# A change to a kernel

A Trainium2 kernel in Tile for eight cores. Each change is traced through the code before it is run; then its result is given, and at the end why.

## The inputs

From the reference program:

~~~python
kernel_name = 'mk_seq_postln_d1_jaxref_r8_70a0e4'
~~~

The reference program's inputs, by name, type and shape, before any split over the cores:

~~~text
L0_attn_states: bfloat16 [8, 256, 128]
L0_attn_Wq: bfloat16 [128, 1024]
L0_attn_bq: bfloat16 [1024]
L0_attn_Wk: bfloat16 [128, 1024]
L0_attn_bk: bfloat16 [1024]
L0_attn_Wv: bfloat16 [128, 1024]
L0_attn_bv: bfloat16 [1024]
L0_attn_Wo: bfloat16 [1024, 128]
L0_attn_bo: bfloat16 [128]
L0_ffn_centroids: bfloat16 [8, 128]
L0_ffn_ln_g: bfloat16 [8, 128]
L0_ffn_ln_b: bfloat16 [8, 128]
L0_ffn_w1: bfloat16 [8, 512, 128]
L0_ffn_b1: bfloat16 [8, 512]
L0_ffn_w2: bfloat16 [8, 128, 512]
L0_ffn_b2: bfloat16 [8, 128]
~~~

## The kernel

This version passes the check below.

~~~python
from concourse import mybir
F32 = mybir.dt.float32
BF16 = mybir.dt.bfloat16
FP16 = mybir.dt.float16
U32 = mybir.dt.uint32
ALU = mybir.AluOpType
ACT = mybir.ActivationFunctionType
AX = mybir.AxisListType
ALL = [list(range(8))]
CORES = ("core_a", "core_b", "hbm")
EPS = 1e-5
def input_shard_spec():
    return {
        "L0_attn_states": (CORES, None, None),
        "L0_ffn_ln_g": (CORES, None),
        "L0_ffn_ln_b": (CORES, None),
        "L0_ffn_w1": (CORES, None, None),
        "L0_ffn_b1": (CORES, None),
        "L0_ffn_w2": (CORES, None, None),
    }
def kernel(tc, ins, outs):
    nc = tc.nc
    out = outs[0]
    V, S, G, T = nc.vector, nc.scalar, nc.gpsimd, nc.tensor
    with tc.sbuf_pool(name="const", bufs=1) as cp, \
         tc.sbuf_pool(name="work", bufs=2) as wp, \
         tc.psum_pool(name="bk", bufs=1) as bkp, \
         tc.manual_schedule():
        def bank(shape, dtype, name, tag):
            return bkp.tile(shape, dtype, name=name, tag=tag)
        x_sb = cp.tile([128, 2, 128], BF16, name="x_sb")
        nc.sync.dma_start(out=x_sb[:], in_=ins["L0_attn_states"][0].rearrange("(t p) d -> p t d", p=128))
        wqkv = [cp.tile([128, 1024], BF16, name="w" + n) for n in "qkv"]
        nc.scalar.dma_start(out=wqkv[0][:], in_=ins["L0_attn_Wq"][:, :])
        nc.sync.dma_start(out=wqkv[1][:], in_=ins["L0_attn_Wk"][:, :])
        nc.scalar.dma_start(out=wqkv[2][:], in_=ins["L0_attn_Wv"][:, :])
        w1n = cp.tile([128, 4, 128], BF16, name="w1n")
        nc.sync.dma_start(out=w1n[:], in_=ins["L0_ffn_w1"][0].rearrange("(p b) d -> p b d", b=4))
        gb = cp.tile([128, 128], BF16, name="gb")
        nc.sync.dma_start(out=gb[:], in_=ins["L0_ffn_ln_g"][0:1, :].to_broadcast([128, 128]))
        lb = cp.tile([128, 128], BF16, name="lb")
        nc.sync.dma_start(out=lb[:], in_=ins["L0_ffn_ln_b"][0:1, :].to_broadcast([128, 128]))
        w2n = cp.tile([128, 512], BF16, name="w2n")
        nc.sync.dma_start(out=w2n[:], in_=ins["L0_ffn_w2"][0])
        b1n = cp.tile([128, 4], BF16, name="b1n")
        nc.sync.dma_start(out=b1n[:], in_=ins["L0_ffn_b1"][0].rearrange("(p b) -> p b", b=4))
        cen = cp.tile([8, 128], BF16, name="cen")
        nc.sync.dma_start(out=cen[:], in_=ins["L0_ffn_centroids"][:, :])
        wo = cp.tile([128, 4, 2, 128], BF16, name="wo")
        nc.sync.dma_start(out=wo[:], in_=ins["L0_attn_Wo"].rearrange("(g i j) d -> i g j d", i=128, j=2))
        bo = cp.tile([1, 128], BF16, name="bo")
        nc.sync.dma_start(out=bo[:], in_=ins["L0_attn_bo"][:].unsqueeze(0))
        b2n = cp.tile([8, 128], BF16, name="b2n")
        nc.sync.dma_start(out=b2n[:], in_=ins["L0_ffn_b2"][:, :])
        brow = cp.tile([128, 128], BF16, name="brow")
        bvr = cp.tile([128, 512], BF16, name="bvr")
        def load_bias(g):
            nc.gpsimd.dma_start(out=brow[32 * g:32 * g + 4, :],
                                in_=ins["L0_attn_b" + "qk"[g // 2]][(g % 2) * 512:(g % 2) * 512 + 512].rearrange("(b p) -> b p", p=128))
        load_bias(0)
        load_bias(1)
        warm = cp.tile([128, 512], BF16, name="warm")
        V.memset(warm[:], 0.0)
        identf = cp.tile([128, 128], F32, name="identf")
        V.memset(identf[:], 0.0)
        selg = cp.tile([128, 4, 4], F32, name="selg")
        V.memset(selg[:], 0.0)
        G.affine_select(out=identf[:], in_=identf[:], compare_op=ALU.not_equal, fill=1.0, base=0,
                        pattern=[[-1, 128]], channel_multiplier=1)
        G.affine_select(out=selg[:], in_=selg[:], compare_op=ALU.not_equal, fill=1.0, base=0,
                        pattern=[[-32, 4], [-1, 4]], channel_multiplier=1)
        load_bias(2)
        load_bias(3)
        for g in range(2):
            nc.gpsimd.dma_start(out=bvr[32 * g:32 * g + 1, :], in_=ins["L0_attn_bv"][g * 512:(g + 1) * 512].unsqueeze(0))
        iota8 = cp.tile([128, 8], F32, name="iota8")
        G.iota(iota8[:], pattern=[[1, 8]], base=0, channel_multiplier=0, allow_small_or_imprecise_dtypes=True)
        tiny = cp.tile([128, 1], F32, name="tiny")
        V.memset(tiny[:], 0.0)
        S.activation(out=tiny[:], in_=tiny[:], func=ACT.Tanh)
        ones = cp.tile([128, 128], BF16, name="ones")
        V.memset(ones[:], 1.0)
        nhalf = cp.tile([128, 2], F32, name="nhalf")
        V.memset(nhalf[:], -0.5)
        vv = cp.tile([128, 2, 16, 66], FP16, name="vv")
        V.memset(vv[:, :, :, 64:66], 1.0)
        cmask = cp.tile([128, 2, 128], FP16, name="cmask")
        V.memset(cmask[:], 1.0)
        G.affine_select(out=cmask[:], in_=cmask[:], compare_op=ALU.is_ge, fill=0.0, base=0,
                        pattern=[[0, 2], [1, 128]], channel_multiplier=-1)
        identb = cp.tile([128, 128], BF16, name="identb")
        V.tensor_copy(identb[:], identf[:])
        sel4 = cp.tile([128, 4], F32, name="sel4")
        V.reduce_sum(sel4[:], selg[:].rearrange("p g b -> p b g"), axis=AX.X)
        sel = cp.tile([128, 4, 128], BF16, name="sel")
        V.tensor_copy(sel[:], sel4[:].unsqueeze(2).to_broadcast([128, 4, 128]))
        identh = cp.tile([128, 128], FP16, name="identh")
        def dummy(dst, n, cols=512):
            for _ in range(n):
                T.matmul(dst[:, 0:cols], lhsT=warm[:, 0:128], rhs=warm[:, 0:cols], start=True, stop=True)
        pw = bank([128, 512], F32, "pw", "ye")
        dummy(pw, 6)
        xT = cp.tile([128, 256], BF16, name="xT")
        for t in range(2):
            pst = bank([128, 128], BF16, "pst", ("av", "pt")[t])
            T.transpose(pst[:], x_sb[:, t, :], identb[:])
            V.tensor_copy(xT[:, t * 128:(t + 1) * 128], pst[:])
        V.tensor_copy(identh[:], identf[:])
        qT = cp.tile([128, 8, 256], FP16, name="qT")
        kT = cp.tile([128, 8, 256], FP16, name="kT")
        def tsl(t):
            return slice(t * 128, (t + 1) * 128)
        def proj_qk(t, i, tag):
            ps = bkp.tile([128, 8, 128], F32, name="ps", tag=tag)
            for h in range(2):
                g = i * 2 + h
                T.matmul(ps[:, h * 4:h * 4 + 4, :], lhsT=brow[32 * g:32 * g + 4, :], rhs=sel[32 * g:32 * g + 4, :, :],
                         start=True, stop=False)
            for b in range(8):
                T.matmul(ps[:, b, :], lhsT=wqkv[i][:, b * 128:(b + 1) * 128], rhs=xT[:, tsl(t)],
                         start=False, stop=(b % 4 == 3))
            S.activation(out=(qT, kT)[i][:, :, tsl(t)], in_=ps[:], func=ACT.Tanh)
        def proj_v(t, tag):
            ps = bkp.tile([128, 1024], F32, name="ps", tag=tag)
            for h in range(2):
                T.matmul(ps[:, h * 512:(h + 1) * 512], lhsT=ones[32 * h:32 * h + 1, :], rhs=bvr[32 * h:32 * h + 1, :], start=True, stop=False)
            for h in range(2):
                T.matmul(ps[:, h * 512:(h + 1) * 512], lhsT=xT[:, tsl(t)], rhs=wqkv[2][:, h * 512:(h + 1) * 512], start=False, stop=True)
            S.activation(out=vv[:, t, :, 0:64], in_=ps[:].rearrange("p (h d) -> p h d", d=64), func=ACT.Tanh)
        cT = cp.tile([128, 8], F32, name="cT")
        def prep_centroids():
            cs = cp.tile([8, 1], F32, name="cs")
            V.reduce_sum(cs[:], cen[:], axis=AX.X)
            V.tensor_scalar(out=cs[:], in0=cs[:], scalar1=1.0 / 128, scalar2=None, op0=ALU.mult)
            cc_ = cp.tile([8, 128], F32, name="cc_")
            V.tensor_scalar(out=cc_[:], in0=cen[:], scalar1=cs[:], scalar2=None, op0=ALU.subtract)
            return cc_
        def prep_centroids_T(cc_):
            pc = bank([128, 8], F32, "pc", "pt")
            T.transpose(pc[:], cc_[:], identf[0:8, 0:8])
            V.tensor_copy(cT[:], pc[:])
        mine = cp.tile([128, 1024], BF16, name="mine")
        wall = cp.tile([128, 8, 1024], BF16, name="wall")
        w1d = cp.tile([128, 4, 128], BF16, name="w1d")
        def expert_arith():
            gs = cp.tile([128, 128], F32, name="gs")
            V.tensor_scalar(out=gs[:], in0=gb[:], scalar1=(1.0 + EPS) ** -0.5, scalar2=None, op0=ALU.mult)
            tb = cp.tile([128, 4, 128], F32, name="tb")
            G.tensor_tensor(out=tb[:], in0=w1n[:], in1=lb[:].unsqueeze(1).to_broadcast([128, 4, 128]), op=ALU.mult)
            tg = cp.tile([128, 4, 128], F32, name="tg")
            V.tensor_tensor(out=tg[:], in0=w1n[:], in1=gs[:].unsqueeze(1).to_broadcast([128, 4, 128]), op=ALU.mult)
            V.tensor_tensor(out=w1d[:], in0=tg[:], in1=tg[:, :, 0:1].to_broadcast([128, 4, 128]), op=ALU.subtract)
            bsum = cp.tile([128, 4], F32, name="bsum")
            V.reduce_sum(bsum[:], tb[:], axis=AX.X)
            V.tensor_tensor(out=w1d[:, :, 0], in0=bsum[:], in1=b1n[:], op=ALU.add)
        def expert_T(src, o, tag):
            pt = bank([128, 512], BF16, "ptw", tag)
            for b in range(4):
                T.transpose(pt[:, b * 128:(b + 1) * 128], src[:, b, :], identb[:])
            V.tensor_copy(mine[:, o:o + 512], pt[:])
        def expert_send():
            with tc.collective(replica_groups=ALL, shared_outs=[wall[:]], sems=1) as cc:
                (recv,) = cc.sems
                inc = cc.remote_dma_broadcast_einops(wall[:], mine[:], remote_sem=recv, repeat="R p f -> S p R f")
                cc.wait_inc(recv, inc, acquire=[wall[:]])
        P, ctx, ctxT, PP = {}, {}, {}, {}
        for t in range(2):
            P[t] = cp.tile([128, 16, t + 1, 128], FP16, name=f"P{t}")
            ctx[t] = cp.tile([128, 16, 64], FP16, name=f"ctx{t}")
            ctxT[t] = cp.tile([128, 8, 128], FP16, name=f"ctxT{t}")
        rcall = cp.tile([128, 32], F32, name="rcall")
        def scores(t, c, tag):
            nk = t + 1
            ng = 8 // nk
            ps = bkp.tile([128, 2, ng // 2, nk, 128], F32, name="ps", tag=tag)
            for j in range(ng):
                h = c * ng + j
                pr = slice((h % 2) * 64, (h % 2) * 64 + 64)
                for k in range(nk):
                    T.matmul(ps[:, h % 2, j // 2, k, :], lhsT=kT[pr, h // 2, tsl(k)], rhs=qT[pr, h // 2, tsl(t)],
                             start=True, stop=True)
            return ps
        def exp(t, c, ps, lo, hi):
            ng = 8 // (t + 1)
            S.activation(out=P[t][:, c * ng + lo:c * ng + hi, :, :].rearrange("p (a b) k q -> p b a (k q)", b=2),
                         in_=ps[:, :, lo // 2:hi // 2].rearrange("p b a k q -> p b a (k q)"), func=ACT.Exp, scale=0.125)
        def mask4(t, g):
            dg = P[t][:, g * 4:g * 4 + 4, t, :]
            G.affine_select(out=dg, in_=dg, compare_op=ALU.is_ge, fill=0.0, base=0,
                            pattern=[[0, 4], [1, 128]], channel_multiplier=-1)
        def mask2(t, p):
            dg = P[t][:, p * 2:p * 2 + 2, t, :]
            V.tensor_tensor(out=dg, in0=dg, in1=cmask[:], op=ALU.mult)
        def av(t, h0, n):
            a = bank([128, n, 66], F32, "av", "av")
            for j in range(n):
                for k in range(t + 1):
                    T.matmul(a[:, j, 0:65], lhsT=P[t][:, h0 + j, k, :], rhs=vv[:, k, h0 + j, 0:65], start=(k == 0), stop=(k == t))
            return a
        def av_norm(t, h0, n, a):
            rc = rcall[:, t * 16 + h0:t * 16 + h0 + n]
            V.reciprocal(rc, a[:, :, 64])
            V.tensor_tensor(out=ctx[t][:, h0:h0 + n, :], in0=a[:, :, 0:64],
                            in1=rc.unsqueeze(2).to_broadcast([128, n, 64]), op=ALU.mult)
        def ctx_T(t, g):
            cv = ctx[t][:, g * 4:g * 4 + 4, :].rearrange("p h d -> p (h d)").rearrange("p (i j) -> p j i", j=2)
            pt = bank([128, 2, 128], FP16, "pt", "pt")
            for j in range(2):
                T.transpose(pt[:, j, :], cv[:, j, :], identh[:])
            V.tensor_copy(ctxT[t][:, g * 2:g * 2 + 2, :], pt[:])
        zt = {}
        def out_mm(t, po, g):
            if g == 0:
                T.matmul(po[:], lhsT=ones[0:1, :], rhs=bo[0:1, :], start=True, stop=False)
            for p in (g * 2, g * 2 + 1):
                T.matmul(po[:], lhsT=ctxT[t][:, p, :], rhs=wo[:, g, p % 2, :], start=False, stop=(p == 7))
        def out_z(t, po):
            zt[t] = z = wp.tile([128, 2, 128], F32, name="z", tag="z")
            S.activation(out=z[:, 0, :], in_=po[:], func=ACT.Tanh)
        def out_mmT(t, po):
            T.matmul(po[:], lhsT=bo[0:1, :], rhs=ones[0:1, :], start=True, stop=False)
            for p in range(8):
                T.matmul(po[:], lhsT=wo[:, p // 2, p % 2, :], rhs=ctxT[t][:, p, :], start=False, stop=(p == 7))
        def out_zT(t, po):
            z = zt[t]
            S.activation(out=z[:, 1, :], in_=po[:], func=ACT.Tanh)
            G.tensor_tensor(out=z[:, 1, :], in0=z[:, 1, :], in1=xT[:, tsl(t)], op=ALU.add)
        F = [dict() for _ in range(2)]
        final = [cp.tile([128, 128], BF16, name=f"final{t}") for t in range(2)]
        def stats(t):
            f = F[t]
            z = zt[t]
            V.tensor_tensor(out=z[:, 0, :], in0=z[:, 0, :], in1=x_sb[:, t, :], op=ALU.add)
            st = wp.tile([128, 6], F32, name="st", tag="st")
            V.bn_stats(st[:], z[:, 0, :])
            mv = f["mv"] = wp.tile([128, 2], F32, name="mv", tag="mv")
            V.bn_aggr(mv[:], st[:])
            r = f["r"] = wp.tile([128, 2], F32, name="r", tag="r")
            ve = wp.tile([128, 2], F32, name="ve", tag="ve")
            V.tensor_scalar(out=ve[:, 1:2], in0=mv[:, 1:2], scalar1=EPS * EPS / (1.0 + EPS), scalar2=None, op0=ALU.add)
            G.tensor_tensor(out=r[:, 1:2], in0=ve[:, 1:2], in1=nhalf[:, 1:2], op=ALU.pow)
            V.tensor_scalar(out=ve[:, 0:1], in0=mv[:, 1:2], scalar1=EPS, scalar2=None, op0=ALU.add)
            G.tensor_tensor(out=r[:, 0:1], in0=ve[:, 0:1], in1=nhalf[:, 0:1], op=ALU.pow)
            xh = f["xh"] = wp.tile([128, 128], FP16, name="xh", tag="xh")
            V.memset(xh[:, 0:1], 1.0)
        def xhat(t):
            f = F[t]
            V.tensor_scalar(out=f["xh"][:, 1:128], in0=zt[t][:, 0, 1:128], scalar1=f["mv"][:, 0:1], scalar2=f["r"][:, 1:2],
                            op0=ALU.subtract, op1=ALU.mult)
        def xhat_T(t):
            f = F[t]
            px = bank([128, 128], FP16, "px", "pt")
            T.transpose(px[:], f["xh"][:], identh[:])
            xhT = f["xhT"] = wp.tile([128, 128], FP16, name="xhT", tag="xhT")
            V.tensor_copy(xhT[:], px[:])
        def affinity(t):
            f = F[t]
            pa = bank([128, 8], F32, "pa", "pt")
            T.matmul(pa[:], lhsT=zt[t][:, 1, :], rhs=cT[:], start=True, stop=True)
            aff = wp.tile([128, 8], F32, name="aff", tag="aff")
            V.tensor_copy(aff[:], pa[:])
            mx = f["mx"] = wp.tile([128, 8], F32, name="mx", tag="mx")
            V.max(mx[:], aff[:])
            ix = wp.tile([128, 8], U32, name="ix", tag="ix")
            V.max_index(ix[:], mx[:], aff[:])
            mask = f["mask"] = wp.tile([128, 8], F32, name="mask", tag="mask")
            V.tensor_scalar(out=mask[:], in0=iota8[:], scalar1=ix[:, 0:1], scalar2=None, op0=ALU.is_equal)
        def alpha(t):
            f = F[t]
            r, mv = f["r"], f["mv"]
            al = f["al"] = wp.tile([128, 1], F32, name="al", tag="al")
            V.tensor_tensor(out=al[:], in0=f["mx"][:, 0:1], in1=r[:, 0:1], op=ALU.mult)
            S.activation(out=al[:], in_=al[:], func=ACT.Tanh, scale=0.5)
            V.tensor_scalar(out=al[:], in0=al[:], scalar1=0.5, scalar2=0.5, op0=ALU.mult, op1=ALU.add)
            am = f["am"] = wp.tile([128, 8], F32, name="am", tag="am")
            V.tensor_scalar(out=am[:], in0=f["mask"][:], scalar1=al[:], scalar2=None, op0=ALU.mult)
        def skip(t):
            f = F[t]
            r2 = wp.tile([128, 1], F32, name="r2", tag="r2")
            G.tensor_scalar(out=r2[:], in0=f["r"][:, 0:1], scalar1=2.0, scalar2=None, op0=ALU.mult)
            f["x2"] = x2 = wp.tile([128, 128], F32, name="x2", tag="x2")
            G.tensor_scalar(out=x2[:], in0=zt[t][:, 0, :], scalar1=f["mv"][:, 0:1], scalar2=r2[:], op0=ALU.subtract, op1=ALU.mult)
        def xmask(t, es, eng):
            f = F[t]
            xe = f.setdefault("xe", None) or wp.tile([128, 8, 128], FP16, name="xe", tag="xe", bufs=1)
            f["xe"] = xe
            for e in es:
                if eng is S:
                    S.activation(out=xe[:, e, :], in_=f["xh"][:], func=ACT.Copy, scale=f["mask"][:, e:e + 1])
                else:
                    eng.tensor_scalar(out=xe[:, e, :], in0=f["xh"][:], scalar1=f["mask"][:, e:e + 1], scalar2=None, op0=ALU.mult)
        def xmask_T(t, c):
            f = F[t]
            xm = f.setdefault("xm", None) or wp.tile([128, 8, 128], FP16, name="xm", tag="xm", bufs=1)
            f["xm"] = xm
            pt = bank([128, 4, 128], FP16, "ptx", "pt")
            for j in range(4):
                T.transpose(pt[:, j, :], f["xe"][:, c * 4 + j, :], identh[:])
            V.tensor_copy(xm[:, c * 4:c * 4 + 4, :], pt[:])
        def residual(t):
            f = F[t]
            pm = bank([8, 128], F32, "pm", "pt")
            T.transpose(pm[:], f["am"][:], identf[:])
            mT = wp.tile([8, 128], BF16, name="mT", tag="mT")
            V.tensor_copy(mT[:], pm[:])
            pb = bank([128, 128], F32, "pb", "pt")
            T.matmul(pb[:], lhsT=mT[:], rhs=b2n[:], start=True, stop=True)
            acc = f["acc"] = wp.tile([128, 128], F32, name="acc", tag="acc")
            V.tensor_tensor(out=acc[:], in0=pb[:], in1=f["x2"][:], op=ALU.add)
        def up(t, e, ph, eng):
            src = F[t]["xm"][:, e, :] if "xm" in F[t] else F[t]["xhT"][:]
            for j in range(4):
                T.matmul(ph[:, j, :], lhsT=wall[:, e, j * 128:(j + 1) * 128], rhs=src, start=True, stop=True)
            hh = wp.tile([128, 4, 128], BF16, name="hh", tag="hh", bufs=4)
            F[t][e] = hh
            if eng is None:
                S.activation(out=hh[:, 0:2], in_=ph[:, 0:2], func=ACT.Relu)
                V.tensor_scalar(out=hh[:, 2:4], in0=ph[:, 2:4], scalar1=0.0, scalar2=None, op0=ALU.max)
            elif eng is S:
                S.activation(out=hh[:], in_=ph, func=ACT.Relu)
            else:
                V.tensor_scalar(out=hh[:], in0=ph, scalar1=0.0, scalar2=None, op0=ALU.max)
        def down(t, e, py, first=True, last=True):
            hh = F[t][e]
            for j in range(4):
                T.matmul(py, lhsT=hh[:, j, :], rhs=wall[:, e, 512 + j * 128:512 + (j + 1) * 128],
                         start=(first and j == 0), stop=(last and j == 3))
            F[t]["y", e] = py
        def accum(t, e, sc=None):
            f = F[t]
            sc = f["am"][:, e:e + 1] if sc is None else sc
            V.scalar_tensor_tensor(out=f["acc"][:], in0=f["y", e], scalar=sc, in1=f["acc"][:], op0=ALU.mult, op1=ALU.add)
        def finish(t):
            f = F[t]
            st = wp.tile([128, 6], F32, name="st2", tag="st2")
            V.bn_stats(st[:], f["acc"][:])
            mv = wp.tile([128, 2], F32, name="mv2", tag="mv2")
            V.bn_aggr(mv[:], st[:])
            r3 = wp.tile([128, 1], F32, name="r3", tag="r3")
            V.tensor_scalar(out=mv[:, 1:2], in0=mv[:, 1:2], scalar1=EPS, scalar2=None, op0=ALU.add)
            G.tensor_tensor(out=r3[:], in0=mv[:, 1:2], in1=nhalf[:, 0:1], op=ALU.pow)
            V.tensor_scalar(out=final[t][:], in0=f["acc"][:], scalar1=mv[:, 0:1], scalar2=r3[:], op0=ALU.subtract, op1=ALU.mult)
        every = [cp.tile([128, 8, 128], BF16, name=f"every{t}") for t in range(2)]
        def gather(t):
            with tc.collective(replica_groups=ALL, shared_outs=[every[t][:]], sems=1) as cc:
                (recv,) = cc.sems
                inc = cc.remote_dma_broadcast_einops(every[t][:], final[t][:], remote_sem=recv, repeat="R p f -> S p R f")
                cc.wait_inc(recv, inc, acquire=[every[t][:]])
            nc.sync.dma_start(out=out[:, t * 128:(t + 1) * 128, :].rearrange("r p d -> p r d"), in_=every[t][:])
        proj_qk(0, 0, "A")
        proj_qk(0, 1, "B")
        expert_arith()
        proj_v(0, "A")
        expert_T(w2n[:].rearrange("p (f b) -> p b f", b=4), 512, "ph")
        pw = bank([128, 512], F32, "pw", "ye")
        cc_ = prep_centroids()
        dummy(pw, 2)
        sc = scores(0, 0, "B")
        exp(0, 0, sc, 0, 8)
        mask4(0, 0)
        mask4(0, 1)
        dummy(pw, 3)
        sc = scores(0, 1, "A")
        exp(0, 1, sc, 0, 8)
        mask4(0, 2)
        mask4(0, 3)
        expert_T(w1d[:], 0, "ph")
        expert_send()
        dummy(pw, 2)
        proj_qk(1, 0, "B")
        prep_centroids_T(cc_)
        a = av(0, 0, 4)
        av_norm(0, 0, 4, a)
        proj_qk(1, 1, "A")
        ctx_T(0, 0)
        a = av(0, 4, 4)
        av_norm(0, 4, 4, a)
        proj_v(1, "B")
        ctx_T(0, 1)
        a = av(0, 8, 4)
        av_norm(0, 8, 4, a)
        sc = scores(1, 0, "A")
        exp(1, 0, sc, 0, 4)
        mask4(1, 0)
        ctx_T(0, 2)
        a = av(0, 12, 4)
        av_norm(0, 12, 4, a)
        po0 = bank([128, 128], F32, "po0", "ye")
        for g in range(3):
            out_mm(0, po0, g)
        sc = scores(1, 1, "B")
        exp(1, 1, sc, 0, 4)
        mask4(1, 1)
        ctx_T(0, 3)
        a = av(1, 0, 4)
        av_norm(1, 0, 4, a)
        out_mm(0, po0, 3)
        out_z(0, po0)
        stats(0)
        sc = scores(1, 2, "A")
        po0T = bank([128, 128], F32, "po0T", "ph")
        out_mmT(0, po0T)
        exp(1, 2, sc, 0, 4)
        out_zT(0, po0T)
        ctx_T(1, 0)
        a = av(1, 4, 4)
        av_norm(1, 4, 4, a)
        sc = scores(1, 3, "B")
        exp(1, 3, sc, 0, 2)
        exp(1, 3, sc, 2, 4)
        mask4(1, 2)
        xhat(0)
        affinity(0)
        ctx_T(1, 1)
        po1 = bank([128, 128], F32, "po1", "ye")
        out_mm(1, po1, 0)
        a = av(1, 8, 4)
        av_norm(1, 8, 4, a)
        xmask(0, range(0, 4), V)
        out_mm(1, po1, 1)
        ctx_T(1, 2)
        mask2(1, 6)
        mask2(1, 7)
        a = av(1, 12, 4)
        av_norm(1, 12, 4, a)
        xmask_T(0, 0)
        out_mm(1, po1, 2)
        ctx_T(1, 3)
        xmask(0, range(4, 8), V)
        phA = bkp.tile([128, 2, 4, 128], F32, name="phA", tag="A")
        py0 = bank([128, 128], F32, "py0", "av")[:]
        out_mm(1, po1, 3)
        up(0, 0, phA[:, 0], S)
        out_z(1, po1)
        po1T = bank([128, 128], F32, "po1T", "ph")
        out_mmT(1, po1T)
        out_zT(1, po1T)
        xmask_T(0, 1)
        stats(1)
        alpha(0)
        up(0, 1, phA[:, 1], S)
        down(0, 0, py0, True, False)
        skip(0)
        up(0, 2, phA[:, 0], S)
        down(0, 1, py0, False, False)
        xhat(1)
        up(0, 3, phA[:, 1], S)
        xhat_T(1)
        affinity(1)
        down(0, 2, py0, False, False)
        up(0, 4, phA[:, 0], S)
        residual(0)
        down(0, 3, py0, False, False)
        phB = bkp.tile([128, 2, 4, 128], F32, name="phB", tag="B")
        def ph2(e):
            return (phB[:, 0], phB[:, 1], phA[:, 0], phA[:, 1])[e % 4]
        def y1(e):
            return bank([128, 128], F32, "y1", ("ye", "pt", "ph", "av")[e % 4])[:]
        up(0, 5, phB[:, 0], S)
        down(0, 4, py0, False, False)
        up(0, 6, phB[:, 1], S)
        down(0, 5, py0, False, False)
        up(0, 7, phA[:, 1], S)
        down(0, 6, py0, False, False)
        alpha(1)
        skip(1)
        up(1, 0, ph2(0), S)
        down(0, 7, py0, False, True)
        up(1, 1, ph2(1), V)
        residual(1)
        accum(0, 7, F[0]["al"][:])
        finish(0)
        up(1, 2, ph2(2), S)
        down(1, 0, y1(0))
        accum(1, 0)
        up(1, 3, ph2(3), S)
        down(1, 1, y1(1))
        accum(1, 1)
        gather(0)
        for e in range(2, 6):
            up(1, e + 2, ph2(e + 2), None if e == 5 else S)
            down(1, e, y1(e))
            accum(1, e)
        for e in range(6, 8):
            down(1, e, y1(e))
            accum(1, e)
        finish(1)
        gather(1)
~~~

## The check

Each version is built for the chip and then run in the instruction-level simulator with its race detector on. The run must end, and the outputs must be finite and agree with the reference within bounds. A version can fail by a data race, a semaphore race, a deadlock, NaN or inf, wrong values, a read of memory that it has not written, or a refusal by the build. The simulator fills memory that was never written with NaN and refuses most reads of bytes that still belong to an earlier tile. Tile gives a tile its slot at its first write; tiles of one tag take their slots in the order in which the code first writes them, while other ready work may be reordered; a deadlock over slots is found when the kernel is built. The race detector takes semaphore waits and drains, with what follows from them, as order. Queue order serves between TensorE's matmuls and transposes, except in the row-tile case below; on another engine it does not order a compute instruction's write after an earlier compute instruction's read, whatever the distance. It also counts as data races, when nothing orders them, two engines on one PSUM bank and 32-partition quadrant, reads included; two matmuls from different row tiles of one tiling mode into one bank and quadrant; and two Pool instructions in which different Q7 cores both read or both write the same 16 partitions, the cores being counted from each operand's start partition. A wait on an engine's compute instruction covers its earlier compute instructions. Most reads of SBUF or PSUM bytes last written under another tensor's name are refused, padding included.

## Change 1, to the kernel above

~~~diff
--- before.py
+++ after.py
@@ -54,11 +54,9 @@
         nc.sync.dma_start(out=b2n[:], in_=ins["L0_ffn_b2"][:, :])
         brow = cp.tile([128, 128], BF16, name="brow")
         bvr = cp.tile([128, 512], BF16, name="bvr")
-        def load_bias(g):
-            nc.gpsimd.dma_start(out=brow[32 * g:32 * g + 4, :],
-                                in_=ins["L0_attn_b" + "qk"[g // 2]][(g % 2) * 512:(g % 2) * 512 + 512].rearrange("(b p) -> b p", p=128))
-        load_bias(0)
-        load_bias(1)
+        for i in range(2):
+            nc.gpsimd.dma_start(out=brow[64 * i:64 * i + 64, :].rearrange("(h p) f -> h p f", p=32)[:, 0:4, :],
+                                in_=ins["L0_attn_b" + "qk"[i]].rearrange("(h b p) -> h b p", b=4, p=128))
         warm = cp.tile([128, 512], BF16, name="warm")
         V.memset(warm[:], 0.0)
         identf = cp.tile([128, 128], F32, name="identf")
@@ -69,10 +67,8 @@
                         pattern=[[-1, 128]], channel_multiplier=1)
         G.affine_select(out=selg[:], in_=selg[:], compare_op=ALU.not_equal, fill=1.0, base=0,
                         pattern=[[-32, 4], [-1, 4]], channel_multiplier=1)
-        load_bias(2)
-        load_bias(3)
-        for g in range(2):
-            nc.gpsimd.dma_start(out=bvr[32 * g:32 * g + 1, :], in_=ins["L0_attn_bv"][g * 512:(g + 1) * 512].unsqueeze(0))
+        nc.gpsimd.dma_start(out=bvr[0:64, :].rearrange("(h p) f -> h p f", p=32)[:, 0:1, :],
+                            in_=ins["L0_attn_bv"].rearrange("(h o f) -> h o f", o=1, f=512))
         iota8 = cp.tile([128, 8], F32, name="iota8")
         G.iota(iota8[:], pattern=[[1, 8]], base=0, channel_multiplier=0, allow_small_or_imprecise_dtypes=True)
         tiny = cp.tile([128, 1], F32, name="tiny")
~~~

### Trace

1. Hunks in order.
   - Hunk 1 removes `load_bias` and its calls for g = 0 and 1. It adds a loop of two gpsimd DMAs, each filling two 4-row groups of `brow` through a 3-D SBUF view, from `L0_attn_bq` or `L0_attn_bk`.
   - Hunk 2 removes `load_bias(2)`, `load_bias(3)` and the two-trip loop filling `bvr` rows 0 and 32. It adds one gpsimd DMA into `bvr` through a 3-D view.
   - No PSUM bank, tag, collective or hand-written semaphore changes.

2. Source side of hunk 1. `ins["L0_attn_b" + "qk"[i]].rearrange("(h b p) -> h b p", b=4, p=128)` splits 1024 elements into h = 2, b = 4, p = 128. Element (h, b, p) sits at 512h + 128b + p. The old source for g was `[(g % 2) * 512 : ... + 512]` as "(b p) -> b p", which is element 512(g % 2) + 128b + p. With g = 2i + h the two agree: i = 0 takes bq for groups 0 and 1, i = 1 takes bk for groups 2 and 3. The source order is right and DRAM has no partition dimension.

3. Intended destination of hunk 1. `brow[64 * i:64 * i + 64, :].rearrange("(h p) f -> h p f", p=32)[:, 0:4, :]` has shape [2, 4, 128], which matches the source. Read flat, trip i = 0 names rows 0..3 and 32..35, and trip i = 1 names rows 64..67 and 96..99. Those are the rows 32g..32g+3 of the old code. The shapes are sound and nothing is out of range in the flat reading.

4. Does the chip address that view flat? One row of `brow` is 128 elements, or 256 bytes in bf16. In [step, count] form the view is [[32 rows, 2], [1 row, 4], [1 element, 128]]. Dim 0 is `h`; dim 1 is `p`, which steps a whole partition. The Trainium skill's page on DMA bandwidth and descriptors covers an SBUF-side DMA pattern whose non-leading dim steps whole partitions. It says that such a pattern builds and runs but mis-addresses, because the partition comes from dim 0 only and later steps are applied inside that partition's row. The exception is a destination walked through a DGE shape register; nothing in the printed lines asks for one.

5. Trip i = 0 by that rule.
   - h = 0, p = 0: partition 0, bytes 0..255 of `brow`. Correct.
   - h = 0, p = 1: partition 0, bytes 256..511 from the start of `brow`, past its 256-byte row.
   - h = 0, p = 2 and p = 3: partition 0, bytes 512..767 and 768..1023.
   - h = 1, p = 0: partition 32, correct; p = 1..3 again run along partition 32 past the row.
   
   Trip i = 1 does the same at partitions 64 and 96. So of sixteen rows intended, only rows 0, 32, 64 and 96 arrive. Rows 1..3, 33..35, 65..67 and 97..99 do not, and 768 bytes per group fall on whatever lies after `brow` in the partition.

6. Does any other line write the missing rows? `brow` is created by `cp.tile([128, 128], BF16, name="brow")` with no memset. The removed `load_bias` calls were its only other writers, and the remaining uses are reads. No line closes this.

7. Who reads them first? `proj_qk(0, 0, "A")` runs h = 0, g = 0: `T.matmul(ps[:, h * 4:h * 4 + 4, :], lhsT=brow[32 * g:32 * g + 4, :], rhs=sel[32 * g:32 * g + 4, :, :], start=True, stop=False)`. The contraction covers partitions 0..3 of `brow`. Partition 0 is written; 1, 2 and 3 are not. The next trip, g = 1, reads 32..35 with 33..35 unwritten; `proj_qk(0, 1, "B")` reads 64..67 and 96..99 with the same gap. `sel` is zero in places there, but zero times NaN would not hide the gap, and the read itself is of memory never written.

8. Could the stray writes fail sooner as a race? `cp` has bufs=1 and tiles get places at first write. `bvr` is the next tile declared, with 1024 bytes per partition. If it follows `brow` directly, the strays at partitions 0 and 32 land in its first 768 bytes, which hunk 2's DMA also writes. Both DMAs are issued by gpsimd, and queue order does not order the completion of one DMA's writes against another's. The placement is not printed, so this is possible and not certain.

9. Hunk 2's destination, `bvr[0:64, :].rearrange("(h p) f -> h p f", p=32)[:, 0:1, :]`, has shape [2, 1, 512]. The later partition dim has count 1, so no step is taken along it. Dim 0 gives partitions 0 and 32. The source "(h o f) -> h o f" gives elements 512h + f, matching the old rows. `proj_v` reads `bvr[32 * h:32 * h + 1, :]` for h = 0, 1: both rows arrive. This access closes.

10. Removed order. The old DMAs had only Tile's dependencies, without hand-written waits, and Tile still derives them from the new accesses. Issuing groups 2 and 3 before the two `affine_select` calls touches no bytes those read. The dtype is BF16 on both sides if the inputs keep it, as for the old DMAs.

11. Could the build stop it first? The rule in step 4 says this form builds; only the plain transposed form is named as rejected by the compiler, and here the order is "(h p) f -> h p f". Whether the builder has its own check for the partition step is not shown. If the simulator resolved the view flat, the kernel would be equivalent to the old one; that is the remaining route to a pass.

12. Weighing. The certain consequence of the stated rule is that twelve rows of `brow` are never written, met at the first bias matmul of `proj_qk(0, 0, "A")` on every schedule. The race in step 8 depends on placement. NaN in the outputs would follow from the same unwritten rows, later. The forecast is a failure by reading unwritten memory, with flat resolution of the view as the main doubt.

Verdict before the run: it reads memory that it has not written, or goes out of bounds (chance of passing: 30 in 100).

### Result

The version read memory that it had not written, or went out of bounds.

~~~text
concourse.bass_interp.WorkerFailure: Worker process crashed during simulation: 1 (exit code 1), 2 (exit code 1), 3 (exit code 1), 4 (exit code 1), 6 (exit code 1), 7 (exit code 1), 8 (exit code 1)
Worker 1 raised ValueError: brow_131: access pattern [[4096, 2], [1, 512]] at element offset 0, with 2-byte elements, spans bytes [0, 1024) of each partition, counted from the tensor's first byte there, but the tensor's bytes there are [0, 256). On trn2 a run past the end does not wrap into the next partition: it lands on whatever is allocated after the tensor in the same one. Keep the access inside the tensor, or allocate one tensor that covers the whole range
(The other workers' errors are in this exception's `raised`, and on stderr.)
~~~

## Trying a fix

Step 5 found it: `[[4096, 2], [1, 512]]` is two partitions 32 rows of 128 apart, each with 4 × 128 elements, 1024 bytes against `brow`'s 256. Rows must lie along dim 0: eight consecutive rows per bias, the half chosen in `sel`, keep one DMA each.

~~~diff
--- before.py
+++ after.py
@@ -56,16 +56,16 @@
         bvr = cp.tile([128, 512], BF16, name="bvr")
         for i in range(2):
-            nc.gpsimd.dma_start(out=brow[64 * i:64 * i + 64, :].rearrange("(h p) f -> h p f", p=32)[:, 0:4, :],
-                                in_=ins["L0_attn_b" + "qk"[i]].rearrange("(h b p) -> h b p", b=4, p=128))
+            nc.gpsimd.dma_start(out=brow[64 * i:64 * i + 8, :],
+                                in_=ins["L0_attn_b" + "qk"[i]].rearrange("(b p) -> b p", p=128))
         warm = cp.tile([128, 512], BF16, name="warm")
         V.memset(warm[:], 0.0)
         identf = cp.tile([128, 128], F32, name="identf")
         V.memset(identf[:], 0.0)
-        selg = cp.tile([128, 4, 4], F32, name="selg")
+        selg = cp.tile([128, 2, 8], F32, name="selg")
         V.memset(selg[:], 0.0)
         G.affine_select(out=identf[:], in_=identf[:], compare_op=ALU.not_equal, fill=1.0, base=0,
                         pattern=[[-1, 128]], channel_multiplier=1)
         G.affine_select(out=selg[:], in_=selg[:], compare_op=ALU.not_equal, fill=1.0, base=0,
-                        pattern=[[-32, 4], [-1, 4]], channel_multiplier=1)
+                        pattern=[[-64, 2], [-1, 8]], channel_multiplier=1)
         nc.gpsimd.dma_start(out=bvr[0:64, :].rearrange("(h p) f -> h p f", p=32)[:, 0:1, :],
                             in_=ins["L0_attn_bv"].rearrange("(h o f) -> h o f", o=1, f=512))
@@ -87,8 +87,8 @@
         identb = cp.tile([128, 128], BF16, name="identb")
         V.tensor_copy(identb[:], identf[:])
-        sel4 = cp.tile([128, 4], F32, name="sel4")
+        sel4 = cp.tile([128, 8], F32, name="sel4")
         V.reduce_sum(sel4[:], selg[:].rearrange("p g b -> p b g"), axis=AX.X)
-        sel = cp.tile([128, 4, 128], BF16, name="sel")
-        V.tensor_copy(sel[:], sel4[:].unsqueeze(2).to_broadcast([128, 4, 128]))
+        sel = cp.tile([128, 8, 128], BF16, name="sel")
+        V.tensor_copy(sel[:], sel4[:].unsqueeze(2).to_broadcast([128, 8, 128]))
         identh = cp.tile([128, 128], FP16, name="identh")
         def dummy(dst, n, cols=512):
@@ -110,6 +110,5 @@
             ps = bkp.tile([128, 8, 128], F32, name="ps", tag=tag)
             for h in range(2):
-                g = i * 2 + h
-                T.matmul(ps[:, h * 4:h * 4 + 4, :], lhsT=brow[32 * g:32 * g + 4, :], rhs=sel[32 * g:32 * g + 4, :, :],
+                T.matmul(ps[:, h * 4:h * 4 + 4, :], lhsT=brow[64 * i:64 * i + 8, :], rhs=sel[64 * i:64 * i + 8, h * 4:h * 4 + 4, :],
                          start=True, stop=False)
             for b in range(8):
~~~

Each bias lands in partitions 64i to 64i+7, all written before the matmuls read them. Row 64i+b of `sel` is one only in block b, so half h picks bias rows 4h to 4h+3 and adds exact zeros otherwise. `sel` grows by 1024 bytes per partition, and both halves now share a row tile but keep separate banks. `bvr` has count 1 in its later partition dim and stays within its 1024-byte row. Little doubt remains. Chance of passing: 88 in 100.

The patched version passed the check.

The pass confirms that the bias rows arrive whole and that the widened `sel` picks the right ones; no chip ran it. The patch cures the fault and keeps the three merged gpsimd DMAs. It gives up the four-row layout: `sel` takes twice the space, and each bias matmul contracts eight rows, four of them against zeros. The `bvr` view passed too, though not tested alone, and no other printed place needs mending.

## Why change 1 failed

The rule is in the message and in the Trainium skill's page on DMA bandwidth and descriptors: partitions come from dim 0 alone, and a run past a row's end stays in the same partition. Before the change each `load_bias` call was safe because the destination `brow[32 * g:32 * g + 4, :]` had the partition in dim 0 and one row of 128 elements behind it.

A chip would be harmed by the failing version: by that page such a DMA writes the excess into whatever follows in the partition, and rows 1 to 3 of each group stay unfilled (not run).

The trace in hindsight. Step 5 decided it, and the message bears out its arithmetic. Step 7 reads the code rightly as to which matmul first uses the missing rows, but step 12 took that for the first failure and so placed it too late: "met at the first bias matmul of `proj_qk(0, 0, "A")`". The message rejects the DMA's destination pattern; no matmul operand has that pattern. Step 11's doubts are settled: the build finished and the simulator did not resolve the view flat. Step 8's overlap with `bvr` rested on unseen placement and stays not run; the patched version lacks it, since its `brow` writes stay inside the rows. Step 9's reading of the `bvr` view agrees with the patched version, which keeps that view and passes.

To carry over. When several small DMAs into SBUF rows are merged through a rearranged view, check that only dim 0 of the SBUF side steps partitions (a later dim of count 1, as in the `bvr` view, takes no step) and that the later dims' run fits in one row of the tile. The exception is the one in step 4, a destination walked through a DGE shape register.
